# A change to a kernel

A Trainium2 kernel in raw Bass. Each change is traced through the code before it is run; then its result is given, and at the end why.

## The inputs

From the reference program:

~~~python
kernel_name = 'mk_seq_preln_d1_jaxref_r4_96f8ed'
_drawn_inputs = setup_inputs
def setup_inputs(seed: int=0):
    np.random.seed(seed)
    _w = jnp.asarray
    def _L0_attn_setup():
        import jax, jax.numpy as jnp
        import numpy as np
        B, T, D = (2, 512, 256)
        H = 16
        HD = D // H
        WINDOW = 128
        N_GLOBAL = 1
        SCALE = 1.0 / np.sqrt(HD)
        def _attend_mask(T):
            idx = jnp.arange(T)
            dist = jnp.abs(idx[:, None] - idx[None, :])
            attend = dist <= WINDOW
            glb = idx < N_GLOBAL
            attend = attend | glb[:, None] | glb[None, :]
            return attend
        key = jax.random.key(seed)
        ks = jax.random.split(key, 5)
        scale_w = 1.0 / np.sqrt(D)
        return {'x': jax.random.normal(ks[0], (B, T, D), dtype=jnp.float32), 'Wq': jax.random.normal(ks[1], (D, D), dtype=jnp.float32) * scale_w, 'Wk': jax.random.normal(ks[2], (D, D), dtype=jnp.float32) * scale_w, 'Wv': jax.random.normal(ks[3], (D, D), dtype=jnp.float32) * scale_w, 'Wo': jax.random.normal(ks[4], (D, D), dtype=jnp.float32) * scale_w}
    _L0_attn_in = _L0_attn_setup()
    def _L0_ffn_setup():
        import jax, jax.numpy as jnp
        import numpy as np
        def _bitlinear(x, w_latent):
            scale = jax.lax.stop_gradient(jnp.clip(jnp.mean(jnp.abs(w_latent), axis=1, keepdims=True), 1e-05, None))
            tern = jnp.clip(jnp.round(w_latent / scale), -1.0, 1.0)
            w = w_latent + jax.lax.stop_gradient(tern - w_latent)
            return x @ (w * scale).T
        key = jax.random.key(seed)
        ks = jax.random.split(key, 6)
        dim, hidden, rank = (256, 1024, 16)
        B, S = (4, 1024)
        x = jax.random.normal(ks[0], (B, S, dim), dtype=jnp.float32)
        w_fc = 0.02 * jax.random.normal(ks[1], (hidden, dim), dtype=jnp.float32)
        w_proj = 0.02 * jax.random.normal(ks[2], (dim, hidden), dtype=jnp.float32)
        u = 0.02 * jax.random.normal(ks[3], (hidden, rank), dtype=jnp.float32)
        v = 0.02 * jax.random.normal(ks[4], (rank, dim), dtype=jnp.float32)
        fast_b = jax.random.normal(ks[5], (rank, rank), dtype=jnp.float32)
        gate = jnp.float32(0.05)
        return {'x': x, 'fast_b': fast_b, 'w_fc': w_fc, 'w_proj': w_proj, 'u': u, 'v': v, 'gate': gate}
    _L0_ffn_in = _L0_ffn_setup()
    _d = {'L0_attn_x': _L0_attn_in['x'], 'L0_attn_Wq': _L0_attn_in['Wq'], 'L0_attn_Wk': _L0_attn_in['Wk'], 'L0_attn_Wv': _L0_attn_in['Wv'], 'L0_attn_Wo': _L0_attn_in['Wo'], 'L0_ffn_fast_b': _L0_ffn_in['fast_b'], 'L0_ffn_w_fc': _L0_ffn_in['w_fc'], 'L0_ffn_w_proj': _L0_ffn_in['w_proj'], 'L0_ffn_u': _L0_ffn_in['u'], 'L0_ffn_v': _L0_ffn_in['v'], 'L0_ffn_gate': _L0_ffn_in['gate']}
    _x0 = _d['L0_attn_x']
    _d['L0_attn_x'] = jax.random.normal(jax.random.fold_in(jax.random.key(seed), 1), (4, 2048, 256), dtype=_x0.dtype)
    del _x0
    return _d
def setup_inputs(seed=0):
    import zlib
    import numpy as np
    out = dict(_drawn_inputs(seed))
    spreads = {}
    factors = {'L0_ffn_fast_b': 8.0, 'L0_ffn_u': 8.0, 'L0_ffn_v': 8.0}
    for name, (base, spread) in spreads.items():
        noise = np.random.default_rng([zlib.crc32(name.encode()), seed]).standard_normal(out[name].shape)
        drawn = base * np.exp(spread * noise) if base else spread * noise
        out[name] = jnp.asarray(drawn.astype(out[name].dtype))
    for name, factor in factors.items():
        out[name] = (out[name] * factor).astype(out[name].dtype)
    return out
~~~

## The kernel

This version passes the check below. Parts that the changes do not touch are left out, as marked.

~~~python
from contextlib import ExitStack
import numpy as np
import concourse.bass as bass
from concourse import mybir
ACT = mybir.ActivationFunctionType
ALU = mybir.AluOpType
AX = mybir.AxisListType
F32 = mybir.dt.float32
F32R = mybir.dt.float32r
BF16 = mybir.dt.bfloat16
P = 128
B, T, D = 4, 2048, 256
# ... lines 13 to 18 left out
GT = 512
TB = GT // P
G = N // GT
GB = T // GT
# ... lines 23 to 30 left out
PLACE = ({HIGH: 0, MID: 1, LOW: 2}, {LOW: 0, MID: 1, HIGH: 2})
# ... lines 32 to 36 left out
NQ = 4
UPG = H // NQ
# ... lines 39 to 46 left out
SUB = 32
SUBS = GT // SUB
QUADS = P // SUB
WINDOW = 2 * P + SUB + 2
BAND_DONE = 1 + 1 + 2 * QUADS
class Group:
    def __init__(self, g):
        self.g, self.par, self.half = g, g % 2, g // 2
        self.ring, self.turn = g % 4, g // 4
        self.batch, self.of_batch = g // GB, g % GB
def wait(eng, sem, value):
    if value > 0:
        eng.wait_ge(sem, value)
# ... lines 60 to 69 left out
class Norm:
    def __init__(self, nc, ctx, name, outer=None, powers=0):
        self.powers = powers
        def sb(n, shape):
            return ctx.enter_context(nc.sbuf_tensor(f"{name}_{n}", shape, F32))
# ... lines 75 to 186 left out
        ins = pe.matmul(out, lhs_lo[k], rhs_hi[k], start=False, stop=(k == n - 1))
# ... lines 188 to 198 left out
def stage_project(nc, x, attn_w, q_dram, k_dram, va_dram, o_dram, weights, sh):
    NB, QR, VS = T // P, 32, VROW + VW
    with ExitStack() as ctx:
        def sb(name, shape, dt=F32):
            return ctx.enter_context(nc.sbuf_tensor(f"p_{name}", shape, dt))
        def sem(name):
            return ctx.enter_context(nc.semaphore(f"p_{name}"))
        xb = sb("x", [P, 4, TB, D])
        xn = sb("xn", [P, 2, TB, D])
        xt_hi = sb("xt_hi", [P, 2, KT, GT], F32R)
# ... lines 209 to 222 left out
        xt_lo = sb("xt_lo", [P, 2, KT, GT], F32R)
        rest = sb("rest", [P, 2 * KT, GT])
        weights.begin_early(nc, ctx)
        ident = sb("ident", [P, P])
        q_parts = sb("q_parts", [P, 2, KT, PARTS, GT], BF16)
# ... lines 228 to 236 left out
        row, s_row = sh.row, sh.s_row0
        banks = [ctx.enter_context(nc.psum_tensor(f"p_bank{i}", [P, GT], F32)) for i in range(8)]
        t_bank, qk_bank, v_bank = banks[0:2], banks[2:6], banks[6:8]
        w_bank, x0_bank = (banks[2], banks[4], banks[6]), banks[7]
        c_bank = x0_bank[:, P:2 * P]
        turn_bank, over_bank, sum_bank, total_bank = banks[0], banks[1], banks[2], banks[3]
# ... lines 243 to 265 left out
        def part_of(q, u, part):
            place = PLACE[u // KT][part]
            if u < KT:
                return q_parts[:, q.par, u, place, :].rearrange("p (n e) -> p n e", e=P)
            return k_parts[:, q.par, u - KT, place, :].rearrange("p (n e) -> p n e", e=KPITCH)[:, :, 1:KPITCH]
        def blocks(bank):
            return bank[:].rearrange("p (n e) -> p n e", e=P)
        block = ctx.enter_context(nc.Block())
        @block.sync
        def _(sp):
# ... lines 276 to 286 left out
            def body(at):
# ... lines 288 to 295 left out
                if q := at(LP):
# ... lines 297 to 303 left out
                    for place in range(PARTS):
                        sp.dma_start(rows[:, place], k_parts[:, q.par, :, place]).then_inc(s_kout[q.par], DMA)
                    sp.wait_ge(s_vout, q.g * TB + TB)
                    sp.dma_start(va_dram[bass.ds(q.g * GT, GT), :].rearrange("(t p) n -> p t n", p=P),
# ... lines 308 to 371 left out
        def _(pe):
# ... lines 373 to 379 left out
            def idle_products(bank, count):
                for n in range(count):
                    pe.matmul(bank[:, 0:P], ones[:], ones[:], start=True, stop=True)
# ... lines 383 to 409 left out
            def body(at):
                def turn():
# ... lines 412 to 424 left out
                for u in range(2 * KT):
                    if u == KT + 1:
                        turn()
# ... lines 428 to 464 left out
            for n in range(NB):
                for b in range(B):
                    ins = pe.matmul(sum_bank[QR * b:QR * b + H, 0:VROW], w0[:, b, n, :], v_of[:, b, n, 0:VROW],
# ... lines 468 to 473 left out
        def _(act):
            act.wait_ge(s_x0v, 3)
            act.activation(x0_sd[:], x0_ve[:], ACT.Sqrt).then_inc(s_x0sd, 1)
            def w_high(w):
                act.wait_ge(s_wt, w + 1)
                for k in range(KT):
                    ins = act.activation(wt_hi[:, w, k].rearrange("p (i d h) -> p i h d", d=HD, h=NQ),
                                         w_bank[w][:, k * D:(k + 1) * D].rearrange("p (h i d) -> p i h d", d=HD, h=NQ),
# ... lines 482 to 556 left out
            act.activation(w0[:].rearrange("p b n h -> p (b n h)"), w0[:].rearrange("p b n h -> p (b n h)"), ACT.Exp
                           ).then_inc(s_rexp, 1)
        @block.vector
        def _(dve):
# ... lines 561 to 580 left out
            def w_low(w):
                dve.wait_ge(s_whi, (1, 3)[w])
                for k in range(KT):
                    ins = dve.tensor_tensor(
                        wt_lo[:, w, k].rearrange("p (i d h) -> p i h d", d=HD, h=NQ),
                        w_bank[w][:, k * D:(k + 1) * D].rearrange("p (h i d) -> p i h d", d=HD, h=NQ),
                        wt_hi[:, w, k].bitcast(F32).rearrange("p (i d h) -> p i h d", d=HD, h=NQ), ALU.subtract)
# ... lines 588 to 590 left out
            def body(at):
# ... lines 592 to 616 left out
                if first:
                    dve.wait_ge(s_x[n.ring], (n.turn + 1) * DMA)
# ... lines 619 to 663 left out
            dve.wait_ge(s_x[2], DMA)
            norm.blocks(dve, xb[:, 2], Group(2), range(TB))
            norm.aggregate(dve, Group(2))
            for i in range(LP, G + LP):
                step(body, i)
            dve.wait_ge(s_vout, G * TB)
            token_maxima(B - 1).then_inc(s_rv, 1)
            dve.wait_ge(s_rpe, 1)
            dve.tensor_reduce(m_neg[:], turn_bank[0:B * H, 0:P], AX.X, ALU.max, negate=True).then_inc(s_rv, 1)
            dve.wait_ge(s_rv, 2)
            dve.tensor_scalar(m_diag[:], ident[0:B * H, 0:B * H], m_neg[:, 0:1], None, ALU.mult).then_inc(s_rv, 1)
            dve.wait_ge(s_rpe, 2)
            for b in range(B):
                ins = dve.tensor_tensor(w0[:, b], s0_of[:, b],
                                        over_bank[:, b * H:(b + 1) * H].unsqueeze(1).broadcast_to([P, NB, H]), ALU.add)
            ins.then_inc(s_rv, 1)
            weights.dve_low(dve)
            for n in range((2 * G - weights.TERN2) // 2, 4 * KT):
                weights.dve_ternary2(dve, n)
            dve.wait_ge(s_rpe, 3)
            dve.wait_ge(s_mask, MASKS)
            dve.reciprocal(rden[:], sum_bank[:, HD:VW]).then_inc(s_rv, 1)
            dve.wait_ge(s_rv, 5)
            dve.scalar_tensor_tensor(out=picked[:].rearrange("p h e -> p (h e)"), in0=sum_bank[:, 0:VROW],
                                     scalar=rden[:, 0:1], in1=own[:].rearrange("p h e -> p (h e)"),
                                     op0=ALU.mult, op1=ALU.mult).then_inc(s_rv, 2)
            dve.wait_ge(s_rpe, 4)
            dve.tensor_copy(row[:], total_bank[0:B, 0:VROW].rearrange("b (h e) -> b h e", h=H)[:, :, 0:HD]
                            ).then_inc(s_rv, 1)
class Unit:
    def __init__(self, n):
        self.n, self.i = n, n % UPB
        self.gi, self.hq, self.batch = self.i // UPG, n % UPG, n // UPB
        self.g, self.gpar = n // UPG, n // UPG % 2
        self.p0, self.q, self.upar, self.uhalf = n % P0_BUFS, n % Q_BUFS, n % 2, n // 2
        self.ghalf = self.g // 2
        self.pair, self.last = n // 2, n % 2 == 1
        self.ppar, self.phalf = self.pair % 2, self.pair // 2
def march(body, lags):
    for i in range(UNITS + lags):
        body(lambda lag, i=i: Unit(i - lag) if 0 <= i - lag < UNITS else None)
SCORE_TILES = ((0, 0, 1, 0, 3), (0, 3, 4, 3, 1),
               (1, 0, 0, 0, 2), (1, 2, 3, 2, 2),
               (2, 0, -1, 0, 1), (2, 1, 2, 1, 3))
# ... lines 708 to 727 stand in the diff
    WORDS = 4 * KT * HID // 2 + 2 * KT * D + HID + 2 * KT * P + 2 * D + MH
    def __init__(self, nc, outer, wo, fast_b, w_fc, w_proj, u, v, gate):
        def sem(name):
            return outer.enter_context(nc.semaphore(f"w_{name}"))
        with ExitStack() as place:
            def sb(name, shape, dt=F32R):
                return place.enter_context(nc.sbuf_tensor(f"w_{name}", shape, dt))
            sb("ahead", [P, NQ * KROW // 2 + Q_BUFS * NQ * GT // 2])
            self.w1_t, self.w2_t = sb("w1_t", [P, KT, HID]), sb("w2_t", [P, MH, D])
            self.wo_hi, self.wo_lo = sb("wo_hi", [P, KT, D]), sb("wo_lo", [P, KT, D])
            self.u_t, self.v_t = sb("u_t", [P, HID]), sb("v_t", [P, KT, 2, P])
            self.mag_row, self.mag = sb("mag_row", [P, 2 * D], F32), sb("mag", [P, MH], F32)
        self.wo, self.fast_b, self.w_fc, self.w_proj, self.u, self.v, self.gate = wo, fast_b, w_fc, w_proj, u, v, gate
        self.s_in, self.s_w1in, self.s_w2in = sem("in"), sem("w1_in"), sem("w2_in")
        self.s_dve, self.s_low, self.s_tern1, self.s_tern2 = sem("vector"), sem("below"), sem("tern1"), sem("tern2")
        self.s_pt, self.s_pc, self.s_lo = sem("turned"), sem("copied"), sem("low")
        self.s_u, self.s_mag, self.s_fill = sem("u"), sem("mag"), sem("fill")
    def begin_early(self, nc, ctx):
        self.u_in = ctx.enter_context(nc.sbuf_tensor("z_u_in", [P, MH, RANK], F32))
        self.u_div = ctx.enter_context(nc.sbuf_tensor("z_u_div", [P, MH, RANK], F32))
        self.u_hi = ctx.enter_context(nc.sbuf_tensor("z_u_hi", [P, MH, RANK], F32R))
    def begin(self, nc, ctx, ident, ones, ring):
        def sb(name, shape, dt=F32):
            return ctx.enter_context(nc.sbuf_tensor(f"z_{name}", shape, dt))
        self.nc, self.ident, self.ones, self.ring = nc, ident, ones, ring
        self.w1_in, self.w2_in, self.wo_in = sb("w1_in", [P, MH, D]), sb("w2_in", [P, KT, HID]), sb("wo_in", [P, KT, D])
        self.v_in, self.fb_t = sb("v_in", [RANK, D]), sb("fb_t", [RANK, RANK])
        self.gate_c = sb("gate", [P, 1])
        self.below = sb("below", [P, D])
        self.mag1, self.half1, self.nhalf1 = sb("mag1", [P, MH]), sb("half1", [P, MH]), sb("nhalf1", [P, MH])
        self.mag2, self.half2, self.nhalf2 = sb("mag2", [P, KT]), sb("half2", [P, KT]), sb("nhalf2", [P, KT])
        self.inv1 = sb("inv1", [P, MH])
        self.u_rows = sb("u_rows", [P, MH, 4, P // 4])
        self.mag_diag = sb("mag_diag", [P, KT, P])
        self.v_low = sb("v_low", [P, KT, RANK])
    def move(self, ident, ring):
        self.ident, self.ring = ident, ring
    SMALL = 5
    def load(self, sp, g):
        with self.nc.allow_non_contiguous_dma(reason="16 by 16, turned"):
            if g == 2:
                sp.dma_start(self.w1_in[:], self.w_fc.rearrange("(m p) k -> p m k", p=P)).then_inc(self.s_w1in, DMA)
            if g == 4:
                sp.dma_start(self.u_in[:], self.u.rearrange("(m p) r -> p m r", p=P)).then_inc(self.s_in, DMA)
# ... lines 772 to 815 left out
    def dve_ternary2(self, dve, n):
        c, m = divmod(n, KT)
# ... lines 818 to 871 left out
    def pe_w1(self, pe, n):
        k, c = divmod(n, 2)
# ... lines 874 to 908 left out
    def act_w1(self, act, n):
        k, c = n // 2, n % 2 * GT
        act.wait_ge(self.s_pt, 3 + n)
        act.activation(self.w1_t[:, k, c:c + GT], self.ring[(2 + n) % 4][:], ACT.Copy).then_inc(self.s_pc, 1)
    def act_u(self, act, n):
        act.wait_ge(self.s_pt, 7 + n)
        act.activation(self.u_t[:, n * GT:(n + 1) * GT], self.ring[2 + n][:], ACT.Copy).then_inc(self.s_pc, 1)
# ... lines 916 to 923 left out
class Shared:
    def __init__(self, nc, outer, ctx, row, band, weights_words):
        def sb(name, shape, dt=F32):
            return ctx.enter_context(nc.sbuf_tensor(f"e_{name}", shape, dt))
        def sem(name):
            return outer.enter_context(nc.semaphore(f"e_{name}"))
        self.nc, self.row, self.band = nc, row, band
        with ExitStack() as place:
            def over(name, shape, dt=F32):
                return place.enter_context(nc.sbuf_tensor(f"f_{name}", shape, dt))
            fill = NQ * KROW // 2 - 4 * TB * D
            self.o_rows = over("o", [P, 2, TB, D])
            self.ot_hi, self.ot_lo = over("o_t_hi", [P, KT, GT], F32R), over("o_t_lo", [P, KT, GT], F32R)
            over("fill0", [P, fill])
            self.xn = over("xn", [P, TB, D])
            self.zs = over("z", [P, GT], F32R)
            over("fill4", [P, NQ * GT // 2 - GT])
            self.r2_hi, self.r2_lo = over("square_hi", [P, 4, GT], F32R), over("square_lo", [P, 4, GT], F32R)
            over("fill5", [P, weights_words])
            self.x_rows = over("x", [P, 4, TB, D])
            over("fill1", [P, fill])
            self.xt_hi, self.xt_lo = over("xt_hi", [P, 2, KT, GT], F32R), over("xt_lo", [P, 2, KT, GT], F32R)
            over("fill2", [P, fill])
            self.r, self.r2 = over("relu", [P, 4, GT]), over("square", [P, 4, GT])
            over("fill3", [P, fill])
        k_first = sb("k0", [P, NQ * KROW // 2])
        q_all = sb("q", [P, Q_BUFS, NQ * GT // 2])
        sb("gap", [P, weights_words])
        k_all = sb("k", [P, UPG - 1, NQ * KROW // 2])
        self.kt = [k.bitcast(BF16).rearrange("p (h t) -> p h t", h=NQ)
                   for k in [k_first[:]] + [k_all[:, q] for q in range(UPG - 1)]]
        self.q_pairs = [q_all[:, i:i + 2].rearrange("p e n -> p (e n)").bitcast(BF16).rearrange("p (h e t) -> p h e t", h=NQ, e=2)
                        for i in range(0, Q_BUFS, 2)]
        self.qw = [self.q_pairs[i // 2][:, :, i % 2] for i in range(Q_BUFS)]
        assert (UNITS - 4) % Q_BUFS == 0 and Q_BUFS * NQ * GT // 2 == TB * D + NQ * GT // 2 + 8 * GT
        self.ident = sb("ident", [P, P])
        self.turned = sb("turned", [P, 2, SUBS, SUB])
        self.p0 = sb("p0", [P, P0_BUFS, SUBS])
        self.t0 = sb("key0_part", [P, 3, SUBS, HD])
        self.den, self.rden = sb("den", [P, 2, SUBS]), sb("rden", [P, 2, SUBS])
        self.num = sb("num", [P, 2, SUBS, HD])
        self.ob = sb("o", [P, 2, SUBS, UPG * HD])
        self.words = (weights_words + Q_BUFS * NQ * GT // 2 + UPG * NQ * KROW // 2 + P + 2 * GT + P0_BUFS * SUBS
# ... lines 967 to 974 stand in the diff
        self.s_o, self.s_out = sem("o"), [sem("out0"), sem("out1")]
        self.s_load, self.s_row0 = [sem(f"qk_in{i}") for i in range(Q_BUFS)], sem("row0_out")
        self.s_band, self.s_zero, self.s_ones = sem("band"), sem("zero"), [sem(f"ones{q}") for q in range(UPG)]
    def rows_of(self, o_dram, g, j):
        c = UPG * HD
        return o_dram[g * GT:(g + 1) * GT, j * c:(j + 1) * c].rearrange("(b r) c -> r b c", r=SUB)
    def keep(self, nc, ctx):
        ctx.enter_context(nc.sbuf_tensor("e_place", [P, self.words], F32))
    LOADS = 1 + len(SINGLES[0])
    @staticmethod
    def chunks_of(u):
        if u.gi == GB - 1:
            return [(u.batch + 1, 0)] if u.batch + 1 < B else []
        return [(u.batch, c) for c in ((0, 1) if u.n < UPG else (u.gi + 1,))]
    def load_unit(self, sp, u, q_dram, k_dram):
        landed = self.s_load[u.q]
        m, i = u.hq // 2, u.hq % 2
        places = [(1, k_dram[b * GB + c:b * GB + c + 1, i, :, :, :, m], self.kt[u.hq][:, :, c * KGT:(c + 1) * KGT])
                  for b, c in self.chunks_of(u)]
        places += [(0, q_dram[u.g:u.g + 1, i, :, :, :, m], self.qw[u.q])]
        for which, src, dst in places:
            src = src.rearrange("a d s h t -> (a d) s h t")
            sp.dma_start(dst[0:PARTS * HD], src.rearrange("d s h t -> (d s) h t")).then_inc(landed, DMA)
            for n, part in enumerate(SINGLES[which]):
                sp.dma_start(dst[(PARTS + n) * HD:(PARTS + n + 1) * HD], src[:, PLACE[which][part]]
# ... lines 1000 to 1007 stand in the diff
        pool.memset(band[:], 0.0).then_inc(self.s_band, 1)
        pool.wait_ge(self.s_band, 1)
        for side, sign in ((0, 1), (1, -1)):
            ins = pool.affine_select(out=tri[:, side], in_=tri[:, side], compare_op=ALU.is_ge, fill=NEG,
                                     base=0, pattern=[[sign, P]], channel_multiplier=-sign)
        ins.then_inc(self.s_band, 1)
        for side, col in ((0, 0), (1, WINDOW - SUB)):
            pool.wait_ge(self.s_band, 2 + side * QUADS)
            for j in range(QUADS):
                rows = slice(j * SUB, (j + 1) * SUB)
                pool.tensor_copy(band[rows, col:col + SUB], tri[rows, side, rows]).then_inc(self.s_band, 1)
    def pool_zeros(self, pool):
        for i in range(Q_BUFS):
            pool.memset(self.qw[i][SLOT_ROWS:P], 0.0).then_inc(self.s_zero, 1)
    def ones_filled(self, eng, q):
        eng.memset(self.kt[q][SLOT_ROWS:P].bitcast(F32), TWO_ONES).then_inc(self.s_ones[q], 1)
    def dve_sums_turned(self, dve, u):
        dve.wait_ge(self.s_sum, u.n + 1)
        wait(dve, self.s_den, u.n - 1)
        wait(dve, self.s_num, u.n - 1)
        dve.transpose(self.turned[:, u.upar].rearrange("p b e -> p (b e)"), self.sum_bank).then_inc(self.s_turned, 1)
    def dve_denominators(self, dve, u):
        dve.wait_ge(self.s_den, u.n + 1)
        dve.reciprocal(self.rden[:, u.upar], self.den[:, u.upar]).then_inc(self.s_rden, 1)
def stage_attend(nc, outer, block, q_dram, k_dram, va_dram, o_dram, sh, weights, feed):
    with ExitStack() as ctx:
        def sb(name, shape, dt=F32):
            return ctx.enter_context(nc.sbuf_tensor(f"a_{name}", shape, dt))
        def sem(name):
            return outer.enter_context(nc.semaphore(f"a_{name}"))
        kt, qw, ident, turned, p0, t0, den, rden, num, ob = (
            sh.kt, sh.qw, sh.ident, sh.turned, sh.p0, sh.t0, sh.den, sh.rden, sh.num, sh.ob)
        vw = sb("v", [P, 2, TB + 2, VROW])
        v0 = sb("v0", [P, 2, UPG * VW])
        band = sh.band
        gate0 = sb("gate0", [P, SUBS])
        masked = sb("masked", [P, QUADS * MASKED - KPITCH + WINDOW])
        mx, mt = sb("max", [P, 2, 2 * TILES]), sb("max_turned", [P, SUB])
        d0 = sb("d0", [P, 2, TILES])
        rest = sb("neg_rest", [P, SUB])
        shift = sb("shift", [P, 2, SHIFT_ROWS, SUB], BF16)
        pe_w = sb("weights", [P, 2, NQ * HEAD_COLS])
        score, sum_bank = sh.score, sh.sum_bank
        weights.move(ident, sh.banks[0:3] + [sum_bank])
# ... lines 1052 to 1056 left out
        s_tile_read, s_score, s_exp, s_sum, s_turned, s_out = (
            sh.s_tile_read, sh.s_score, sh.s_exp, sh.s_sum, sh.s_turned, sh.s_out)
# ... lines 1059 to 1066 left out
        def keys_of(gi, j):
            start = (gi * TB + j // QUADS - 1) * KPITCH + 1 + j % QUADS * SUB
            return start, max(0, -start), min(WINDOW, KROW - start)
        def key0_scores(u):
            return bass.AP(masked, KEY0 + u.upar * TB * KPITCH,
                           [masked[:].ap[0], [KPITCH, TB], [MASKED - SUB, QUADS]])
        def masked_place(u, j):
            t, quad = divmod(j, QUADS)
            return quad * MASKED + (u.upar * TB + t) * KPITCH
# ... lines 1076 to 1078 left out
        def _(sp):
            def body(at):
                if (u := at(L_SHIFT)) and u.last:
                    if u.n < Q_BUFS:
                        sp.wait_ge(s_zero, u.n + 1)
                    for part, ready in ((HIGH, s_high), (MID, s_mid), (LOW, s_low)):
                        sp.wait_ge(ready, u.pair + 1)
                        row = sh.q_pairs[u.q // 2][SLOT_ROWS + part:SLOT_ROWS + part + 1]
                        sp.dma_start(row.rearrange("s h e (b r) -> s (h e b) r", r=SUB), shift[:, u.ppar, part, :]
                                     ).then_inc(s_row[u.ppar], DMA)
                if (u := at(L_SHIFT)) and u.hq == 0:
                    wait(sp, s_sum, u.n - UPG)
                    lo, hi = window(u.gi)
                    sp.dma_start(vw[:, u.gpar, lo:hi, :],
                                 va_dram[bass.ds(u.g * GT + (lo - 1) * P, (hi - lo) * P), :]
                                 .rearrange("(w p) n -> p w n", p=P)).then_inc(s_v[u.gpar], DMA)
                if (u := at(L_SHIFT)) and u.gi == 0 and u.hq == 0:
                    wait(sp, s_t0, (u.batch - 1) * UPB)
                    for j in range(QUADS):
                        sp.dma_start(v0[j * SUB:(j + 1) * SUB, u.batch % 2],
                                     va_dram[bass.ds(u.batch * T, 1), j * UPG * VW:(j + 1) * UPG * VW]
                                     .to_broadcast((SUB, UPG * VW))).then_inc(s_v0[u.batch % 2], DMA)
                if (u := at(0)) and u.n >= PRELOADED:
                    wait(sp, s_score, (u.n - Q_BUFS) * CHUNKS + CHUNKS)
# ... lines 1103 to 1108 left out
                if (u := at(L_OUT)) and u.hq == UPG - 1 and u.n < UNITS - 1:
                    sp.wait_ge(s_o, u.n + 1)
                    for j in range(QUADS):
                        dst, src = sh.rows_of(o_dram, u.g, j), ob[j * SUB:(j + 1) * SUB, u.gpar]
                        if u.gi == 0:
                            sp.dma_start(dst[1:SUB, 0], src[1:SUB, 0]).then_inc(s_out[u.gpar], DMA)
# ... lines 1115 to 1118 left out
        def _(pool):
# ... lines 1120 to 1124 left out
            for j in range(QUADS):
                pool.memset(gate0[j * SUB:j * SUB + 1, QUADS:QUADS + 1], 0.0).then_inc(s_gate0, 1)
# ... lines 1127 to 1131 left out
            def cut(u, half, side):
                if side == 0:
                    pool.wait_ge(s_exp, u.n * CHUNKS + (half + 1) * CHUNKS // 2)
                first, sign = ((CUT_AHEAD, 1), (CUT_BEHIND, -1))[side]
                blocks = pe_w[:, u.upar].rearrange("p (a c q) -> p a c q", a=2, q=P)[:, half, first::CUT_STEP, :]
                pool.affine_select(out=blocks, in_=blocks, compare_op=ALU.is_ge, fill=0.0, base=0,
                                   pattern=[[0, NQ // 2 * HEAD_COLS // P // CUT_STEP], [sign, P]],
                                   channel_multiplier=-sign).then_inc(s_cut, 1)
            def body(at):
                um, us, uo = at(L_SHIFT), at(L_SCORE), at(L_OUT)
                if uo:
                    pool.wait_ge(s_turned, uo.n + 1)
                    pool.tensor_tensor(den[:, uo.upar], turned[:, uo.upar, :, HD], p0[:, uo.p0], ALU.add
                                       ).then_inc(s_den, 1)
                    pool.tensor_tensor(num[:, uo.upar], turned[:, uo.upar, :, 0:HD], t0[:, uo.n % 3], ALU.add
                                       ).then_inc(s_num, 1)
                if us:
                    pool.wait_ge(s_p0, us.n + 1)
                    if us.gi == 0:
                        pool.tensor_tensor(p0[:, us.p0], p0[:, us.p0], gate0[:], ALU.mult).then_inc(s_gate, 1)
                        pool.wait_ge(s_gate, us.batch * UPG + us.hq + 1)
                        pool.wait_ge(s_v0[us.batch % 2], (us.batch // 2 + 1) * QUADS * DMA)
                    wait(pool, s_num, us.n - 2)
                    pool.tensor_tensor(
                        t0[:, us.n % 3], v0[:, us.batch % 2, us.hq * VW:us.hq * VW + HD].unsqueeze(1).broadcast_to([P, SUBS, HD]),
                        p0[:, us.p0].unsqueeze(2).broadcast_to([P, SUBS, HD]), ALU.mult).then_inc(s_t0, 1)
                if um and um.last:
                    pool.wait_ge(s_mid, um.pair + 1)
                    pool.tensor_tensor(shift[:, um.ppar, LOW, :], rest[:], shift[:, um.ppar, MID, :], ALU.subtract
                                       ).then_inc(s_low, 1)
                if um:
                    pool.wait_ge(s_tile_read, um.n * TILES + TILES)
                    wait(pool, s_p0, um.n - 1)
                    pool.tensor_tensor(d0[:, um.upar].rearrange("p (t j) -> p t j", j=QUADS), key0_scores(um),
                                       mx[:, um.ppar, um.upar * TILES:(um.upar + 1) * TILES].rearrange("p (t j) -> p t j", j=QUADS), ALU.subtract
                                       ).then_inc(s_d0, 1)
                if uo:
                    pool.wait_ge(s_num, uo.n + 1)
                    pool.wait_ge(s_rden, uo.n + 1)
                    if uo.hq == 0:
                        wait(pool, s_out[uo.gpar], stored(uo))
                    o = ob[:, uo.gpar, :, uo.hq * HD:(uo.hq + 1) * HD]
                    pool.tensor_tensor(o, num[:, uo.upar], rden[:, uo.upar].unsqueeze(2).broadcast_to([P, SUBS, HD]),
                                       ALU.mult).then_inc(s_o, 1)
                if us:
                    if us.n == UNITS - 1:
                        feed.norm.power(pool, Group(0))
                    cut(us, 0, 0)
                    cut(us, 0, 1)
                    cut(us, 1, 0)
                    cut(us, 1, 1)
            march(body, L_OUT)
        @block.tensor
        def _(pe):
            def body(at):
                ux, us, up = at(L_MAX), at(L_SCORE), at(L_SUM)
                def max_tile(j):
                    if not ux:
                        return
                    if j == 0:
                        pe.wait_ge(s_load[ux.q], sh.loaded(ux))
# ... lines 1193 to 1199 stand in the diff
                def score_bank(n):
                    if not us:
                        return
                    h, third = divmod(n, 3)
                    if n == 0:
                        if us.n == 0:
                            pe.wait_ge(s_init, 3)
# ... lines 1207 to 1225 stand in the diff
                        return
                    kb = SUM_ORDER[o]
                    if o == 0:
                        pe.wait_ge(s_cut, up.n * 4 + 4)
                        wait(pe, s_turned, up.n)
                        if up.hq == 0:
                            pe.wait_ge(s_v[up.gpar], (up.ghalf + 1) * DMA)
                    if in_group(up.gi, kb):
                        third, col, _, qb, m = [x for x in SCORE_TILES if x[2] == kb][0]
                        for j in range(NQ):
                            c0 = j * HEAD_COLS + third * GT + col * P
                            h = j * UPG + up.hq
                            ins = pe.matmul(sum_bank[32 * j:32 * j + VW, qb * P:(qb + m) * P],
                                            vw[:, up.gpar, kb + 1, h * VW:h * VW + VW],
                                            pe_w[:, up.upar, c0:c0 + m * P], start=(o == 0),
                                            stop=(o == len(SUM_ORDER) - 1), skip_group_check=True)
                        if o == len(SUM_ORDER) - 1:
                            ins.then_inc(s_sum, 1)
                for _, n in BEFORE_TILES:
                    score_bank(n)
                for j in range(TILES):
                    max_tile(j)
                    if ux and ux.n == 0 and j in (1, 3):
                        pe.wait_ge(s_ident, 2)
                        weights.pe_w1(pe, 2 + j // 2)
                    if ux and ux.n == 0 and j in (5, 7):
                        weights.pe_u(pe, j // 2 - 2)
                    if ux and ux.n == 0 and j in (9, 11, 13, 15):
                        weights.pe_w2(pe, j // 2 - 4)
                    if ux and ux.n == 1 and j == 3:
                        weights.pe_mag(pe)
                    for kind, n in AFTER_TILE[j]:
                        if kind == "score":
                            score_bank(n)
                        else:
                            sum_block(n)
                    if us and us.n == UNITS - 2 and j == 2:
                        feed.pe_turn_o(pe, Group(0))
                    if us and us.n == UNITS - 2 and j == TILES - 1:
                        feed.pe_attention(pe, Group(0))
                    if us and us.n == UNITS - 1 and j == TILES - 1:
                        feed.pe_turn_o(pe, Group(1))
                    if up and up.n == UNITS - 1 and j == TILES - 1:
                        feed.pe_turn_norm(pe, Group(0))
                        feed.pe_attention(pe, Group(1))
            march(body, L_OUT - 1)
        @block.scalar
        def _(act):
            act.wait_ge(s_ident, 2)
            act.activation(kt[0][SLOT_ROWS:P].bitcast(F32).rearrange("p h t -> p (h t)"),
                           ident[SLOT_ROWS:P, 0:1].broadcast_to([P - SLOT_ROWS, NQ * KROW // 2]), ACT.Copy,
                           bias=TWO_ONES, scale=0.0).then_inc(s_ones[0], 1)
            for n in (2, 3):
                weights.act_w1(act, n)
            for n in range(2):
                weights.act_u(act, n)
            for n in range(4):
                weights.act_w2(act, n)
            def body(at):
                us, um, uo = at(L_SCORE), at(L_SHIFT), at(L_OUT)
                if uo and uo.n == UNITS - 2:
                    feed.act_o_high(act, Group(1))
                for c in range(CHUNKS):
                    if us:
# ... lines 1290 to 1297 stand in the diff
                        act.activation(shift[:, um.ppar, HIGH, :], mt[:], ACT.Copy, scale=-1.0).then_inc(s_high, 1)
                    if um and um.last and c == 2:
                        act.wait_ge(s_rest, um.pair + 1)
                        act.activation(shift[:, um.ppar, MID, :], rest[:], ACT.Copy).then_inc(s_mid, 1)
                    if um and c == CHUNKS - 1:
                        act.wait_ge(s_d0, um.n + 1)
                        wait(act, s_den, um.n + 1 - P0_BUFS)
                        act.activation(p0[:, um.p0], d0[:, um.upar, :], ACT.Exp).then_inc(s_p0, 1)
                if uo and uo.n == UNITS - 2:
                    feed.act_norm_high(act, Group(0))
                if um and um.n == 0:
                    weights.act_mag(act)
                    act.wait_ge(weights.s_pc, weights.COPIES)
                    for bank in (score[0], score[1], sum_bank):
                        act.activation(bank[:], ident[:, 0:1].broadcast_to(list(bank.shape)), ACT.Copy, scale=0.0
                                       ).then_inc(s_init, 1)
            march(body, L_OUT)
        @block.vector
        def _(dve):
            dve.wait_ge(sh.s_band, BAND_DONE)
            def body(at):
                ux, um, us, uo = at(L_MAX), at(L_SHIFT), at(L_SCORE), at(L_OUT)
                if um and um.last:
                    dve.wait_ge(s_tile_read, um.n * TILES + TILES)
                    wait(dve, s_rest, um.pair)
                    dve.transpose(mt[:], mx[:, um.ppar, :]).then_inc(s_m, 1)
                if uo and uo.n < UNITS - 2:
                    sh.dve_sums_turned(dve, uo)
                for j in range(TILES):
                    if um and um.last and j == 4:
                        dve.wait_ge(s_high, um.pair + 1)
                        wait(dve, s_low, um.pair)
                        dve.scalar_tensor_tensor(out=rest[:], in0=mt[:], scalar=-1.0,
                                                 in1=shift[:, um.ppar, HIGH, :], op0=ALU.mult, op1=ALU.subtract
# ... lines 1332 to 1338 stand in the diff
                            wait(dve, s_d0, ux.n)
                        dve.wait_ge(s_tile, ux.n * TILES + j + 1)
                        dve.tensor_tensor_reduce(
                            out=masked[:, place + lo:place + hi], in0=bank[:, lo:hi],
                            in1=band[:, lo:hi], scale=1.0, scalar=NEG, op0=ALU.add, op1=ALU.max,
                            accum_out=mx[:, ux.ppar, ux.upar * TILES + j:ux.upar * TILES + j + 1]).then_inc(s_tile_read, 1)
                    if us and us.n == UNITS - 2 and j == 6:
                        feed.dve_o_high(dve, Group(0))
                        feed.dve_o_low(dve, Group(0))
                    if uo and uo.n == UNITS - 3 and j == 4:
                        feed.dve_x1(dve, Group(0))
                        feed.dve_front(dve, Group(0))
                    if uo and j == 11:
                        sh.dve_denominators(dve, uo)
                if uo and uo.n == UNITS - 3:
                    feed.norm.rstd_power(dve, Group(0))
                    feed.dve_o_low(dve, Group(1))
                    feed.dve_scale(dve, Group(0), range(TB))
                    sh.dve_sums_turned(dve, Unit(UNITS - 2))
                    feed.dve_norm_low(dve, Group(0))
                if uo and uo.n == UNITS - 2:
                    sh.dve_sums_turned(dve, Unit(UNITS - 1))
                    feed.dve_x1(dve, Group(1))
            march(body, L_OUT - 1)
class Feed:
    def __init__(self, nc, ctx, x, o_dram, sh, weights, out):
        def sem(name):
            return ctx.enter_context(nc.semaphore(f"f_{name}"))
        self.sh, self.w = sh, weights
        self.scaled = ctx.enter_context(nc.sbuf_tensor("f_scaled", [P, 2, 2 * D], F32))
        self.norm = Norm(nc, ctx, "n2", powers=1)
        banks = sh.banks
        self.t_bank, self.a_bank, self.h_bank, self.y_bank = banks[5:7], banks[0:2], banks[2:4], (banks[4], banks[7])
        self.o_dram = o_dram
        self.x_v = x.rearrange("b (g t p) d -> (b g) p t d", t=TB, p=P)
        self.out_v = out.rearrange("b (g t p) d -> (b g) p t d", t=TB, p=P)
        self.s_oin, self.s_xin = [sem("o_in0"), sem("o_in1")], [sem(f"x_in{i}") for i in range(4)]
        self.s_ot, self.s_oth, self.s_otc, self.s_a, self.s_x1 = (
            sem("o_turned"), sem("o_high"), sem("o_low"), sem("attn"), sem("x1"))
        self.s_xt, self.s_hi, self.s_lo = sem("xn_turned"), sem("xt_hi"), sem("xt_lo")
        self.s_h, self.s_r, self.s_sq, self.s_r2hi, self.s_r2lo = (
            sem("hidden"), sem("relu"), sem("square"), sem("square_hi"), sem("square_lo"))
        self.s_z, self.s_zhi, self.s_zlo = sem("z"), sem("z_high"), sem("z_low")
        self.s_y, self.s_yc, self.s_fin = sem("y"), sem("y_scaled"), sem("final")
# ... lines 1383 to 1388 left out
    def load_o(self, sp, q):
        sh = self.sh
        if q.g == 0:
            sp.wait_ge(sh.s_score, (UNITS - 3) * CHUNKS)
# ... lines 1393 to 1400 left out
        sp.dma_start(sh.o_rows[:, q.par], self.o_dram[q.g * GT:(q.g + 1) * GT, :]
                     .rearrange("(t p) d -> p t d", p=P)).then_inc(self.s_oin[q.par], DMA)
    def load_x(self, sp, q):
        if q.g == 0:
            sp.wait_ge(self.sh.s_score, (UNITS - 2) * CHUNKS)
        wait(sp, self.s_out[q.ring], q.turn * DMA)
        sp.dma_start(self.sh.x_rows[:, q.ring], self.x_v[q.g]).then_inc(self.s_xin[q.ring], DMA)
    def store_attention(self, sp):
        sh = self.sh
        sp.wait_ge(sh.s_o, UNITS)
        for j in range(QUADS):
            sp.dma_start(sh.rows_of(self.o_dram, G - 1, j), sh.ob[j * SUB:(j + 1) * SUB, (G - 1) % 2]
# ... lines 1413 to 1421 left out
    def pe_turn_o(self, pe, q, z=None):
        pe.wait_ge(self.s_oin[q.par], (q.half + 1) * DMA)
        if q.g == 0:
            pe.wait_ge(self.sh.s_tile_read, UNITS * TILES)
# ... lines 1426 to 1446 left out
    def pe_attention(self, pe, q):
        w, sh = self.w, self.sh
        pe.wait_ge(self.s_otc, q.g * KT + KT)
        if q.g == 1:
            pe.wait_ge(sh.s_exp, UNITS * CHUNKS)
# ... lines 1452 to 1460 left out
        w, sh = self.w, self.sh
# ... lines 1462 to 1478 left out
        sh = self.sh
# ... lines 1480 to 1510 left out
        sh = self.sh
# ... lines 1512 to 1519 left out
        sh = self.sh
# ... lines 1521 to 1532 left out
    def dve_x1(self, dve, q):
        dve.wait_ge(self.s_xin[q.ring], (q.turn + 1) * DMA)
# ... lines 1535 to 1555 left out
        sh = self.sh
# ... lines 1557 to 1580 left out
    sh, norm = feed.sh, feed.norm
# ... lines 1582 to 1688 left out
def layer(nc, x, wq, wk, wv, wo, fast_b, w_fc, w_proj, u, v, gate, out):
    q_dram = nc.dram_tensor("q_parts", [G, UPG // KT, HD, PARTS, NQ, KT, GT], BF16, kind="Internal").ap()
    k_dram = nc.dram_tensor("k_parts", [G, UPG // KT, HD, PARTS, NQ, KT, KGT], BF16, kind="Internal").ap()
    va_dram = nc.dram_tensor("v_ones", [N, VROW], F32, kind="Internal").ap()
    o_dram = nc.dram_tensor("attention", [N, D], F32, kind="Internal").ap()
    with ExitStack() as outer:
        row = outer.enter_context(nc.sbuf_tensor("row", [B, H, HD], F32))
        band = outer.enter_context(nc.sbuf_tensor("band", [P, -(-WINDOW // 16) * 16], BF16))
        with ExitStack() as place:
            weights = Weights(nc, outer, wo, fast_b, w_fc, w_proj, u, v, gate)
            sh = Shared(nc, outer, place, row, band, Weights.WORDS)
# ... lines 1700 to 1722 left out
~~~

## The check

Each version is built for the chip and then run in the instruction-level simulator with its race detector on. The run must end, and the outputs must be finite and agree with the reference within bounds. A version can fail by a data race, a semaphore race, a deadlock, NaN or inf, wrong values, a read of memory that it has not written, or a refusal by the build. The simulator fills memory that was never written with NaN and refuses most reads of bytes that still belong to an earlier tile.

## Change 1, to the kernel above

~~~diff
--- before.py
+++ after.py
@@ -708,20 +708,19 @@
 HEAD_COLS = 3 * GT
 CUT_AHEAD, CUT_BEHIND, CUT_STEP = 0, 2, 3
 SUM_ORDER = (1, -1, 2, 4, 0, 3)
-CHUNK_COLS = ((0, 2 * GT), (2 * GT, HEAD_COLS))
-CHUNKS = 2 * NQ
+CHUNK = 2 * GT
+CHUNKS = NQ * HEAD_COLS // CHUNK
 TILES = SUBS
-TURN_BANKS = 4
+TURN_BANKS = 3
 MASKED = 2 * TB * KPITCH
 KEY0 = P
 L_MAX, L_SHIFT, L_SCORE, L_SUM, L_OUT = 2, 3, 5, 6, 7
 STORES = (3 * QUADS, 2 * QUADS)
 BEFORE_TILES = (("score", 0), ("score", 1))
 AFTER_TILE = (
-    (), (("score", 2),), (), (), (("score", 3), ("score", 4), ("score", 5)),
-    (), (), (("sum", 0),), (("score", 6), ("score", 7), ("sum", 1)),
-    (), (("sum", 2),), (("score", 8), ("score", 9), ("score", 10)),
-    (), (), (("sum", 3), ("score", 11), ("sum", 4)), (("sum", 5),))
+    (), (), (("score", 2), ("score", 3), ("score", 4), ("score", 5)), (), (),
+    (("sum", 0), ("score", 6), ("score", 7)), (), (), (("score", 8), ("score", 9), ("sum", 1)), (("sum", 2),), (),
+    (("score", 10), ("score", 11), ("sum", 3)), (), (("sum", 4),), (("sum", 5),), ())
 def in_group(gi, kb):
     return not (gi == 0 and kb == -1) and not (gi == GB - 1 and kb == TB)
 class Weights:
@@ -967,8 +966,8 @@
                       + 3 * SUBS * HD + 4 * SUBS + 2 * SUBS * HD + 2 * SUBS * UPG * HD)
         psum = ctx.enter_context(nc.psum_tensor("e_psum", [P, 8, GT], F32))
         self.banks = [psum[:, i, :] for i in range(8)]
-        self.score = [psum[:, 0:2, :].rearrange("p a n -> p (a n)"), psum[:, 2, :]]
-        self.sum_bank, self.turn = self.banks[4], [self.banks[i] for i in (3, 5, 6, 7)]
+        self.score = [psum[:, 2 * i:2 * i + 2, :].rearrange("p a n -> p (a n)") for i in range(2)]
+        self.sum_bank, self.turn = self.banks[4], self.banks[5:8]
         self.s_score, self.s_exp, self.s_sum, self.s_turned, self.s_tile_read = (
             sem("score"), sem("exp"), sem("sum"), sem("sum_turned"), sem("tile_read"))
         self.s_den, self.s_rden, self.s_num = sem("den"), sem("rden"), sem("num")
@@ -1000,8 +999,8 @@
                              ).then_inc(landed, DMA)
     def loaded(self, u):
         return sum(self.LOADS * (1 + len(self.chunks_of(Unit(n)))) for n in range(u.q, u.n + 1, Q_BUFS)) * DMA
-    def tile_bank(self, j):
-        return self.turn[j % TURN_BANKS]
+    def tile_bank(self, u, j):
+        return self.turn[(u.n * TILES + j) % TURN_BANKS]
     def pool_band(self, pool, tri):
         band = self.band
         pool.memset(tri[:], 0.0)
@@ -1193,7 +1192,7 @@
                     wait(pe, s_tile_read, ux.n * TILES + j + 1 - TURN_BANKS)
                     start, lo, hi = keys_of(ux.gi, j)
                     for h in range(NQ):
-                        ins = pe.matmul(sh.tile_bank(j)[h * SUB:(h + 1) * SUB, lo:hi],
+                        ins = pe.matmul(sh.tile_bank(ux, j)[h * SUB:(h + 1) * SUB, lo:hi],
                                         qw[ux.q][0:SLOT_ROWS, h, j * SUB:(j + 1) * SUB],
                                         kt[ux.hq][0:SLOT_ROWS, h, start + lo:start + hi], start=True, stop=True)
                     ins.then_inc(s_tile, 1)
@@ -1207,19 +1206,18 @@
                         if us.n < UPG:
                             pe.wait_ge(s_ones[us.hq], 1)
                         pe.wait_ge(s_row[us.ppar], (us.phalf + 1) * DMA * SHIFT_ROWS)
-                    if third == 0:
-                        wait(pe, s_exp, us.n * CHUNKS + 2 * h - 1)
-                    if third == 2:
-                        wait(pe, s_exp, us.n * CHUNKS + 2 * h)
+                    piece, second = divmod(n, 2)
+                    if not second:
+                        wait(pe, s_exp, us.n * CHUNKS + piece - 1)
                     tiles = [x for x in SCORE_TILES if x[0] == third and in_group(us.gi, x[2])]
                     for _, col, kb, qb, m in tiles:
                         k0 = (us.gi * TB + kb) * KPITCH + 1
-                        c0 = third % 2 * GT + col * P
+                        c0 = second * GT + col * P
                         ins = pe.matmul(
-                            score[third // 2][:, c0:c0 + m * P],
+                            score[piece % 2][:, c0:c0 + m * P],
                             kt[us.hq][:, h, k0:k0 + P],
                             qw[us.q][:, h, qb * P:(qb + m) * P], start=True, stop=True)
-                    if third >= 1:
+                    if second:
                         ins.then_inc(s_score, 1)
                 def sum_block(o):
                     if not up:
@@ -1290,8 +1288,7 @@
                         act.wait_ge(s_score, us.n * CHUNKS + c + 1)
                         if c == 0:
                             wait(act, s_sum, us.n - 1)
-                        lo, hi = (c // 2 * HEAD_COLS + x for x in CHUNK_COLS[c % 2])
-                        act.activation(pe_w[:, us.upar, lo:hi], score[c % 2][:], ACT.Exp).then_inc(s_exp, 1)
+                        act.activation(pe_w[:, us.upar, c * CHUNK:(c + 1) * CHUNK], score[c % 2][:], ACT.Exp).then_inc(s_exp, 1)
                     if um and um.last and c == 0:
                         act.wait_ge(s_m, um.pair + 1)
                         wait(act, s_row[um.ppar], um.phalf * DMA * SHIFT_ROWS)
@@ -1332,7 +1329,7 @@
                                                  ).then_inc(s_rest, 1)
                     if ux:
                         start, lo, hi = keys_of(ux.gi, j)
-                        bank, place = sh.tile_bank(j), masked_place(ux, j)
+                        bank, place = sh.tile_bank(ux, j), masked_place(ux, j)
                         if j == 0:
                             wait(dve, s_d0, ux.n - 1)
                         if j == TILES - QUADS:
~~~

### Trace

1. Hunks in order.
 - `CHUNK_COLS` gives way to `CHUNK = 2*GT` = 1024. `CHUNKS` goes from 8 to 4*1536/1024 = 6. `TURN_BANKS` goes from 4 to 3. `AFTER_TILE` is reordered.
 - `score[1]` grows from bank 2 to banks 2-3. `turn` becomes banks 5, 6, 7. `sum_bank` stays bank 4.
 - `tile_bank(u, j)` indexes by `(u.n*TILES + j) % 3`. The PE caller follows.
 - `score_bank` pairs tiles by `piece, second = divmod(n, 2)`, with new `s_exp` waits, score offsets and `s_score` increments.
 - ACT's exp writes `pe_w[c*CHUNK:(c+1)*CHUNK]`.
 - The DVE caller of `tile_bank` follows.

2. `AFTER_TILE` by count. The entries are 5 + 6 + 5 = 16 = `TILES`. Scores 0 and 1 stand in `BEFORE_TILES`, 2 to 5 after tile 2, 6 and 7 after 5, 8 and 9 after 8, 10 and 11 after 11. Sums 0..5 follow tiles 5, 8, 9, 11, 13, 14. Each item appears once and in order, so every `then_inc` on `s_score` and `s_sum` is still met once.

3. Layout of weights. Is a score at n read by the sum at the same place? The sum reads `j*HEAD_COLS + third*GT + col*P`, which is n*512 + col*128 with n = 3j + third. PE writes `score[piece % 2]` at `second*GT + col*P`, and ACT copies piece c to c*1024. So n = 5 (head 1, third 2) goes to piece 2, buffer 0, offset 512, then to pe_w 2048+512 = 2560 = 5*512. n = 11 goes to piece 5, buffer 1, offset 512, then to 5632 = 11*512. They agree.

4. Reuse of score buffers. Piece p overwrites piece p-2. `wait(pe, s_exp, us.n * CHUNKS + piece - 1)`: for unit 0, piece 2 waits for 1 (exp 0 done), and pieces 0 and 1 wait for nothing. For unit 1, piece 0 waits for 5 (exps 0..4 of unit 0; piece 4 was the last in buffer 0) and piece 1 waits for 6. In unit 7, piece 5 waits for 46 = 42+4, exp 3 done. Each covers the right predecessor. No matmul is skipped by the wait on even n only, since the odd n follows on the same queue.

5. `s_score`. The increment rides on the last matmul of the odd n. Could an odd n have no tile? Third 0 always has kb 1, third 1 has kb 0 and 3, third 2 has kb 2, so `ins` is always fresh. The Trainium skill's TensorE page states that MATMULs start and complete in program order, so the increment covers the even n as well. ACT waits for `us.n*6 + c + 1`, matching.

6. Columns that no tile writes. At gi = 0 the first 128 columns of third 2 are skipped, and at the last gi column 3 of third 0. ACT still reads them. They now hold whatever n-4 or an earlier unit left, instead of the same third's value. Is bank 3 ever unwritten? `for bank in (score[0], score[1], sum_bank)` zeroes `bank[:]` by its own shape, now [P, 1024] for `score[1]`, and PE waits for `s_init` 3. The stale values are finite scores, and `in_group` keeps the sum from using their exps. Closed.

7. Pool's cuts. `s_exp >= u.n*6 + (half+1)*6//2` gives 3 and 6. Three pieces are 3072 columns, exactly two heads, and half 0 of `pe_w` is columns 0..3071. ACT's next write starts at 3072, so no overlap exists with a cut in progress.

8. Reuse of `pe_w`. ACT at c = 0 waits for `s_sum >= us.n-1`, all sums of unit us-2, the last user of that parity. Later chunks follow on the strict FIFO.

9. Turn banks. Tile t = 16n + j writes bank t % 3 after `s_tile_read >= t+1-3`, that is tile t-3 read. Unit 1, j = 0: t = 16, bank index 1, predecessor 13, also index 1, wait 14. DVE uses the same `ux` and formula. With j alone the wrap 15 to 16 would have broken (15%3 = 0, then 0 again), but the unit term removes that. No PE write meets a DVE read in one bank; ACT works in banks 0-3 while DVE reads 5-7 or 4.

10. Deadlock: scores 4 and 5 now come after tile 2. Score 4 needs exp 0, which ACT issues before its c = 0 wait for `s_m`. Score 6 after tile 5 needs exp 1, behind `s_m`; DVE raises that at the step's start from earlier tiles. Score 8 after tile 8 needs exp 2, issued before the `s_rest` wait. Score 10 after tile 11 needs exp 3, behind `s_rest`, which DVE gives at j = 4 after tiles 0..3. All were issued long before.

11. Sum 0 now follows tile 5. It waits for `s_cut >= up.n*4 + 4`: the cuts of up are in pool's previous step and depend on exps whose scores PE issued in its previous step. `s_turned >= up.n` is raised at the start of DVE's current step for uo = up-1. At j = 12 DVE waits for d0 of the previous unit; pool needs `s_mid`, hence exp 2 and scores 4, 5, already issued after tile 2. No cycle.

12. ACT side tasks sit at c = 0, 2 and `CHUNKS - 1` = 5, all within 0..5. SP's `(u.n - Q_BUFS)*CHUNKS + CHUNKS`, `load_o` and `load_x` scale with whole units.

13. Early weight copies. `weights.move` gives banks 0, 1, 2 and 4; bank 3 is not among them. ACT's zeroing waits for `weights.COPIES` first. Those banks are disjoint from 5-7, where unit 0's tiles now begin.

14. The tail. `t_bank` is banks 5-6; `pe_turn_o` of group 0 waits for `s_tile_read >= UNITS*TILES`, and it stands at us.n = UNITS-2, when `ux` is None. `h_bank` is banks 2-3. Its users come after `pe_attention(Group(1))`, whose `s_exp >= UNITS*CHUNKS` now also covers bank 3. Does `pe_attention(Group(0))`, issued before the scores of UNITS-1, use bank 3? DVE reads it in `dve_x1` during the step of UNITS-1, so its output must lie outside banks 0-2 and 4 in the passing version. Banks 3, 5, 6 and 7 were open to it, and bank 3 is now a score bank. The deciding lines are left out. `s_otc` is awaited first, so `t_bank` may be free for it. This stays open, not a finding.

15. PE order at the tail: `pe_turn_o(Group(0))` at j = 2 now follows scores 2..5 of UNITS-2, which need only exp 0 of that unit and older exps. DVE waits for it at j = 6. `pe_attention(Group(0))` at j = 15 needs DVE's `dve_o_low` from j = 6. Both are reachable.

16. Weighing. All printed counts, offsets and waits agree, and no printed line yields a fault. The riskiest new access is PE's score write into bank 3; `s_init` and `s_exp ... + piece - 1` order it against ACT. The remaining doubt is group 0's attention bank in the unprinted lines. The forecast is a pass.

Verdict before the run: it passes the check (chance of passing: 75 in 100).

### Result

The version passed the check. It also gave the right result on a Trainium2 chip.

## Why change 1 passed

A near version failed with a data race:

~~~text
PsumBankConflict: PSUM bank conflict (core 0): DVE READ(e_psum) and the earlier PE WRITE(e_psum) both use PSUM bank 5, partitions 0-31, and nothing orders them: the earlier instruction is PE instruction #1128 and engine DVE is only synchronized with PE instructions through #1123.
Prior Instruction I-5635 :  PE Matmult wait:S[e_tile_read]>=14 out=[dt.float32@e_psum_set+2688:[[4096, 32], [1, 162]]] in=[dt.bfloat16@e_k_set:[[24768, 96], [1, 162]], dt.bfloat16@e_q_set+512:[[12288, 96], [1, 32]]] start_tensor_calc=True stop_tensor_calc=True tile_size=(128, 32) tile_position=(0, 0) 
[cut]
~~~

From that version to this one:

~~~diff
--- before.py
+++ after.py
@@ -1000,6 +1000,6 @@
     def loaded(self, u):
         return sum(self.LOADS * (1 + len(self.chunks_of(Unit(n)))) for n in range(u.q, u.n + 1, Q_BUFS)) * DMA
-    def tile_bank(self, j):
-        return self.turn[j % TURN_BANKS]
+    def tile_bank(self, u, j):
+        return self.turn[(u.n * TILES + j) % TURN_BANKS]
     def pool_band(self, pool, tri):
         band = self.band
@@ -1193,5 +1193,5 @@
                     start, lo, hi = keys_of(ux.gi, j)
                     for h in range(NQ):
-                        ins = pe.matmul(sh.tile_bank(j)[h * SUB:(h + 1) * SUB, lo:hi],
+                        ins = pe.matmul(sh.tile_bank(ux, j)[h * SUB:(h + 1) * SUB, lo:hi],
                                         qw[ux.q][0:SLOT_ROWS, h, j * SUB:(j + 1) * SUB],
                                         kt[ux.hq][0:SLOT_ROWS, h, start + lo:start + hi], start=True, stop=True)
@@ -1330,5 +1330,5 @@
                     if ux:
                         start, lo, hi = keys_of(ux.gi, j)
-                        bank, place = sh.tile_bank(j), masked_place(ux, j)
+                        bank, place = sh.tile_bank(ux, j), masked_place(ux, j)
                         if j == 0:
                             wait(dve, s_d0, ux.n - 1)
~~~

The riskiest place is the wrap from one unit to the next, now that `TURN_BANKS` is 3 and `TILES` is 16. PE writes tile t = 16n + j after `ux.n * TILES + j + 1 - TURN_BANKS` reads, which proves only that tile t-3 has been read. `(u.n * TILES + j) % TURN_BANKS` makes t-3 the last tile in the same bank. For unit 1, j = 0, t = 16 goes to bank 6, as tile 13 did, and the wait is 14.

The near version used `j % TURN_BANKS`. Tile 15 then took bank 5 and tile 16 took bank 5 again, while the wait of 14 left tile 15 possibly unread. The message shows this write: `e_tile_read]>=14`, and offset 2688 = 5*512 + 128, 162 columns wide, which is tile 0's clipped window. The DVE instruction is cut off; it is likely the read of tile 15.

With four banks, as before, 16 divides evenly, so `j % 4` equalled t % 4.

The rule comes from the message and from the Trainium skill's PSUM page: two engines must be ordered on one bank and quadrant. The bank arithmetic comes from the code. The near version was not run on a chip as far as shown; the page describes a hardware error and wrong data for such a collision.

The trace in hindsight. The forecast was right. Step 9 decided it: index 1 for tiles 13 and 16, wait 14, and the clash of 15 with 16 under j alone.

Step 9 is false in "ACT works in banks 0-3": ACT also zeroes `sum_bank`, bank 4.

Step 11 is false for the last unit in "raised at the start of DVE's current step": `sh.dve_sums_turned(dve, Unit(UNITS - 2))` stands at the end of the previous step.

Step 14 rests on left-out lines, both for the users of `h_bank` and for group 0's attention bank. Its "must lie outside banks 0-2 and 4" is an inference from the order of the last unit's scores and `dve_x1`; the printed `a_bank` is `banks[0:2]`, and the lines that choose the bank for group 0 are left out. The pass settles that the simulator finds no conflict there, and the chip result was right.

To carry over. When the number of rotating PSUM banks changes, check that the bank index and the reuse wait count the same running tile number, above all where the tiles per unit are no multiple of the banks.
